# A change to a kernel

A Trainium2 kernel in raw Bass. Each change is traced through the code before it is run; then its result is given, and at the end why.

## The inputs

From the reference program:

~~~python
kernel_name = 'mk_sandwich_d1_jaxref_r8_128839'
_drawn_inputs = setup_inputs
def setup_inputs(seed: int=0):
    np.random.seed(seed)
    _w = jnp.asarray
    def _L0_attn_setup():
        import jax, jax.numpy as jnp
        import numpy as np
        INFTY_APPROX = 1e+30
        ROTARY_BASE = 10000.0
        ATTN_SCALE = 1.0 / 128.0
        def rope(x):
            T, D = (x.shape[-2], x.shape[-1])
            half = D // 2
            pos = jnp.arange(T, dtype=jnp.float32)[:, None]
            freqs = jnp.power(ROTARY_BASE, -jnp.arange(half, dtype=jnp.float32) / half)[None, :]
            rad = pos * freqs
            cos = jnp.cos(rad).astype(x.dtype)
            sin = jnp.sin(rad).astype(x.dtype)
            even, odd = jnp.split(x, 2, axis=-1)
            r_even = even * cos - odd * sin
            r_odd = even * sin + odd * cos
            return jnp.concatenate([r_even, r_odd], axis=-1)
        key = jax.random.key(seed)
        ks = jax.random.split(key, 5)
        B, T, M, H, D = (2, 256, 256, 16, 128)
        stddev = M ** (-0.5)
        return {'x': jax.random.normal(ks[0], (B, T, M), dtype=jnp.float32), 'wq': stddev * jax.random.normal(ks[1], (M, H, D), dtype=jnp.float32), 'wk': stddev * jax.random.normal(ks[2], (M, H, D), dtype=jnp.float32), 'wv': stddev * jax.random.normal(ks[3], (M, H, D), dtype=jnp.float32), 'wo': stddev * jax.random.normal(ks[4], (H, D, M), dtype=jnp.float32)}
    _L0_attn_in = _L0_attn_setup()
    def _L0_ffn_setup():
        import jax, jax.numpy as jnp
        import numpy as np
        ALPHA = 1.702
        LIMIT = 7.0
        TOP_K = 4
        B, S, H = (1, 128, 256)
        E, D = (16, 256)
        key = jax.random.key(seed)
        ks = jax.random.split(key, 7)
        s = 0.02
        return {'hidden_states': jax.random.normal(ks[0], (B, S, H), dtype=jnp.float32), 'router_weight': jax.random.normal(ks[1], (E, H), dtype=jnp.float32) * s, 'router_bias': jax.random.normal(ks[2], (E,), dtype=jnp.float32) * s, 'gate_up_proj': jax.random.normal(ks[3], (E, H, 2 * D), dtype=jnp.float32) * s, 'gate_up_proj_bias': jax.random.normal(ks[4], (E, 2 * D), dtype=jnp.float32) * s, 'down_proj': jax.random.normal(ks[5], (E, D, H), dtype=jnp.float32) * s, 'down_proj_bias': jax.random.normal(ks[6], (E, H), dtype=jnp.float32) * s}
    _L0_ffn_in = _L0_ffn_setup()
    _d = {'L0_attn_x': _L0_attn_in['x'], 'L0_attn_wq': _L0_attn_in['wq'], 'L0_attn_wk': _L0_attn_in['wk'], 'L0_attn_wv': _L0_attn_in['wv'], 'L0_attn_wo': _L0_attn_in['wo'], 'L0_ffn_router_weight': _L0_ffn_in['router_weight'], 'L0_ffn_router_bias': _L0_ffn_in['router_bias'], 'L0_ffn_gate_up_proj': _L0_ffn_in['gate_up_proj'], 'L0_ffn_gate_up_proj_bias': _L0_ffn_in['gate_up_proj_bias'], 'L0_ffn_down_proj': _L0_ffn_in['down_proj'], 'L0_ffn_down_proj_bias': _L0_ffn_in['down_proj_bias']}
    _x0 = _d['L0_attn_x']
    _d['L0_attn_x'] = jax.random.normal(jax.random.fold_in(jax.random.key(seed), 1), (4, 256, 256), dtype=_x0.dtype)
    del _x0
    return _d
def setup_inputs(seed=0):
    import zlib
    import numpy as np
    out = dict(_drawn_inputs(seed))
    spreads = {}
    factors = {}
    for name, (base, spread) in spreads.items():
        noise = np.random.default_rng([zlib.crc32(name.encode()), seed]).standard_normal(out[name].shape)
        drawn = base * np.exp(spread * noise) if base else spread * noise
        out[name] = jnp.asarray(drawn.astype(out[name].dtype))
    for name, factor in factors.items():
        out[name] = (out[name] * factor).astype(out[name].dtype)
    return out
~~~

## The kernel

This version passes the check below. Parts that the changes do not touch are left out, as marked.

~~~python
from contextlib import ExitStack
import numpy as np
import concourse.bass as bass
from concourse import mybir
F32 = mybir.dt.float32
F32R = mybir.dt.float32r
I32 = mybir.dt.int32
U32 = mybir.dt.uint32
ALU = mybir.AluOpType
ACT = mybir.ActivationFunctionType
AX_X = mybir.AxisListType.X
P = 128
B, T, M = 4, 256, 256
H, D = 16, 128
E, DF, TOP = 16, 256, 4
N = B * T
KM = M // P
TILES = N // P
SLOTS = B * H
LEAD = 4
QR = 3
RAW = 3
EPS = 1e-5
NEG = -1e30
ALPHA, LIMIT = 1.702, 7.0
TILE_MAX = (N * TOP + E * (P - 1)) // P
EARLY = ((N - T) * TOP - E * (P - 1) + P - 1) // P
REGION = N
ROW = M + 32
TOKEN = M + E
BLANK = E * REGION
XG, XT, AR, YR, SUMS, LATE = 9, 2, 3, 5, 3, 3
FILL_STEP = 4
SENTINEL = -3.0e38
FILL = 3.0e38
def block_kernel(nc, x_d, wq_d, wk_d, wv_d, wo_d, rw_d, rb_d, gu_d, gub_d, dn_d, dnb_d,
                 rope_cos_d, rope_sin_d, mask_d, ident_d, out_d):
    ctx = ExitStack()
    with ctx:
        def sb(name, shape, dt=F32):
            return ctx.enter_context(nc.sbuf_tensor(name, shape, dt))
        def sem(name):
            return ctx.enter_context(nc.semaphore(name))
        scopes = [ExitStack()]
        def part(name, shape, dt=F32):
            return scopes[-1].enter_context(nc.sbuf_tensor(name, shape, dt))
# ... lines 47 to 66 left out
        before = sb("before", [P, P])
# ... lines 68 to 72 left out
        earlier = sb("earlier", [P, TILES + 1, E])
# ... lines 74 to 113 left out
        V = part("V", [P, 2, 2, 2 * D])
# ... lines 115 to 155 left out
        rows_d = nc.dram_tensor("rows_d", (BLANK + P, ROW), F32).ap()
        sum_d = [nc.dram_tensor(f"sum{i}_d", (N + P, M), F32).ap() for i in range(SUMS)]
        bank = [ctx.enter_context(nc.psum_tensor(f"bank{i}", [P, 512], F32)) for i in range(8)]
# ... lines 159 to 229 left out
        dve_stat = sem("dve_stat")
# ... lines 231 to 246 left out
        dve_earlier = sem("dve_earlier")
# ... lines 248 to 270 left out
        pe_rank = sem("pe_rank")
# ... lines 272 to 275 left out
        pe_early_count = sem("pe_early_count")
# ... lines 277 to 280 left out
        NORMS = ([("x", u) for u in range(B)] + [n for u in range(B) for n in (("a", u), ("b", u))]
                 + [("moe", u) for u in range(B)])
        APPLIED = [n for n in NORMS if n[0] != "a"]
# ... lines 284 to 292 left out
        DVE_HEADS, DVE_PAIRS = 2, 1
        def qk_split(eng, h):
            if h < DVE_HEADS:
                eng.wait_ge(dve_qk, h + 1)
            else:
                eng.wait_ge(pool_qk, h + 1 - DVE_HEADS)
        def v_split(eng, g):
            if g < DVE_PAIRS:
                eng.wait_ge(dve_v, g + 1)
            else:
                eng.wait_ge(pool_v, g + 1 - DVE_PAIRS)
        LAST = TILE_MAX - LATE
        TWO = LAST - 5
        HOME = [i % SUMS if i < TWO else (TWO + (i - TWO) % 2) % SUMS for i in range(LAST)]
        def added(i):
            return 16 * HOME[:i + 1].count(HOME[i])
        def entry(i, column):
            t, j = (early_table, i) if i < EARLY else (table, i - EARLY)
            return t[0:1, column * P + j:column * P + j + 1]
        block = ctx.enter_context(nc.Block())
        @block.sync
        def _(sp):
            def load_x(u):
                sp.dma_start(x[:, 2 * u:2 * u + 2, :], x_rows[:, 2 * u:2 * u + 2, :]).then_inc(dma_x[u], 16)
            def load_qk(h):
                sp.dma_start(raw_qk[h % RAW][:, 0, :, :], wq_cols[h]).then_inc(dma_qk[h % RAW], 16)
                sp.dma_start(raw_qk[h % RAW][:, 1, :, :], wk_cols[h]).then_inc(dma_qk[h % RAW], 16)
            def load_v(g):
                sp.dma_start(raw_v[:, :, :], wv_cols[g]).then_inc(dma_v, 16)
            def load_o(h):
                sp.dma_start(raw_o[h % 2][:, :], wo_d[h]).then_inc(dma_o[h % 2], 16)
# ... lines 324 to 333 left out
            def load_gu(e):
                sp.dma_start(gu_w[:, e, :, :], gu_rows[e]).then_inc(dma_gu, 16)
            def load_dn(e):
                sp.dma_start(dn_w[:, e, :, :], dn_rows[e]).then_inc(dma_dn, 16)
            def fill_blank(j, n):
                sp.dma_start(blank_rows[:, j:j + n, :], blank[:, :].unsqueeze(1).broadcast_to([P, n, ROW])).then_inc(dma_blank, 16)
            def start_sum(r):
                sp.wait_ge(act_start, r + 1)
                sp.dma_start(sum_rows[0][:, 2 * r:2 * r + 2, :], started[:, :, :]).then_inc(dma_start, 16)
            for h in range(RAW, H):
# ... lines 344 to 348 left out
                if h == 4:
# ... lines 350 to 352 left out
                    sp.dma_start(dnb[:, :], dnb_d).then_inc(dma_small, 16)
                if h % 2 == 0 and h >= 6:
                    v_split(sp, h // 2 - 2)
                    load_v(h // 2 - 1)
# ... lines 357 to 386 left out
            def load_rows(i):
                row = sp.value_load(entry(i, 1), min_val=0, max_val=BLANK)
                if i >= XG:
                    sp.wait_ge(dma_sum[HOME[i - XG]], added(i - XG))
                sp.dma_start(xg[:, i % XG, :], rows_d[bass.ds(row, P), :]).then_inc(dma_xg[i % XG], 16)
# ... lines 392 to 429 left out
        def _(pool):
            pool.memset(minus_half[:, :], -0.5).then_inc(pool_const, 1)
            pool.wait_ge(pool_const, 1)
            def power(kind, u):
                n = NORMS.index((kind, u))
                cols = slice(2 * n, 2 * n + 2)
                pool.wait_ge(dve_var, n + 1)
                pool.tensor_tensor(rstd[:, cols], var_eps[:, cols], minus_half[:, :], ALU.pow).then_inc(pool_rstd, 1)
                pool.wait_ge(pool_rstd, n + 1)
                pool.tensor_tensor(shift[:, cols], minus_mean[:, cols], rstd[:, cols], ALU.mult).then_inc(pool_shift, 1)
            def low(out, raw, high, ready, n, done):
                pool.wait_ge(ready, n)
                pool.tensor_tensor(out, raw, high.bitcast(F32), ALU.subtract).then_inc(done, 1)
            def low_qk(h):
                low(qk_l[:, h, :, :, :], raw_qk[h % RAW][:, :, :, :], qk_h[:, h, :, :, :], act_qk, h + 1, pool_qk)
            def low_v(g):
                low(wv_l[:, g, :, :], raw_v[:, :, :], wv_h[:, g, :, :], act_wv, g + 1, pool_v)
            def low_o(h):
                low(wo_l[:, h, :], raw_o[h % 2][:, :], wo_h[:, h, :], dve_wo, h + 1, pool_o)
            def times_sine(n):
                pool.wait_ge(act_swap, n + 1)
                v = by_sin[:, n % 2, :].rearrange("p (b t) -> p b t", b=2)
                pool.tensor_tensor(v, v, rope_sin[:, :].unsqueeze(1).broadcast_to([P, 2, T]), ALU.mult).then_inc(pool_sin, 1)
            def scatter(t, k):
                pool.indirect_dma_start(out=rows_d, out_offset=bass.IndirectOffsetOnAxis(
                    ap=slot_of[:, t, k:k + 1].bitcast(U32), axis=0), in_=xrow[:, t, :], in_offset=None).then_inc(dma_scatter, 16)
            def may_scatter(r):
                pool.wait_ge(act_norm, B + r + 1)
                pool.wait_ge(dve_route, r + 1)
                pool.wait_ge(dve_slot, r + 1)
# ... lines 460 to 496 left out
            for n in range(SLOTS):
                b, h = n // H, n % H
                if b == 0 and h >= 1 and h + 5 < H:
                    low_qk(h + 5)
                if n + LEAD < SLOTS:
                    times_sine(n + LEAD)
                if b == 0:
                    if h + 1 < H:
                        low_o(h + 1)
                    if h % 2 == 1 and h // 2 + 2 < H // 2:
                        low_v(h // 2 + 2)
                    if h in (1, 2, 3):
# ... lines 509 to 538 left out
            def add_rows(i):
                pool.wait_ge(act_y, i + 1)
                if i >= SUMS:
                    pool.wait_ge(dma_sum[HOME[i]], added(i) - 16)
                pool.indirect_dma_start(out=sum_d[HOME[i]], out_offset=bass.IndirectOffsetOnAxis(
                    ap=xg[:, i % XG, TOKEN:TOKEN + 1].bitcast(U32), axis=0), in_=y[:, i % YR, :], in_offset=None,
                    compute_op=ALU.add).then_inc(dma_sum[HOME[i]], 16)
# ... lines 546 to 562 left out
        def _(sc):
            def copy(out, in_):
                return sc.activation(out, in_, ACT.Copy)
            def high_qk(h):
                sc.wait_ge(dma_qk[h % RAW], 32 * (h // RAW) + 32)
                copy(qk_h[:, h, :, :, :], raw_qk[h % RAW][:, :, :, :]).then_inc(act_qk, 1)
            def high_v(g):
                sc.wait_ge(dma_v, 16 * g + 16)
                copy(wv_h[:, g, :, :], raw_v[:, :, :]).then_inc(act_wv, 1)
            def swap(n):
                sc.wait_ge(pe_qk, n + 1)
                if n >= 2:
                    sc.wait_ge(dve_rope, n - 1)
                copy(by_sin[0:64, n % 2, :], ps_qk[n % 2][64:128, :])
                copy(by_sin[64:128, n % 2, :], ps_qk[n % 2][0:64, :]).then_inc(act_swap, 1)
            def softmax_exp(n):
                sc.wait_ge(dve_max, n + 1)
                if n >= 2:
                    sc.wait_ge(pe_pT, n - 1)
                for i, (lo, hi) in enumerate([(0, P), (P, P + T)]):
                    e = sc.activation(prob[:, n % 2, lo:hi], score[:, n % 2, lo:hi], ACT.Exp,
                                      bias=row_bias[:, n % 2, i:i + 1], scale=-1.0,
                                      accum_out=row_sum[:, n % 2, i:i + 1])
                e.then_inc(act_exp, 1)
            def values(m):
                sc.wait_ge(pe_v, m + 1)
                if m >= 2:
                    sc.wait_ge(pe_oT, 2 * m - 2)
                copy(V[:, m % 2, :, :], ps_v[:, :].rearrange("p (s c) -> p s c", s=2)).then_inc(act_v, 1)
            def oT_high(n):
                sc.wait_ge(pe_oT, n + 1)
                if n >= 2:
                    sc.wait_ge(pe_r, n - 1)
                copy(oT_h[:, n % 2, :], ps_oT[:, 0:T]).then_inc(act_oT, 1)
            def probT_out(n):
                sc.wait_ge(pe_pT, n + 1)
                copy(probT[:, :], ps_pT[:, 0:P + T]).then_inc(act_pT, 1)
            def normalise(kind, u, out, src, each_tile=None):
                n = NORMS.index((kind, u))
                sc.wait_ge(pool_shift, n + 1)
                for i in range(2):
                    m = sc.activation(out[:, 2 * u + i, :], src[:, 2 * u + i, :], ACT.Identity,
                                      bias=shift[:, 2 * n + i:2 * n + i + 1], scale=rstd[:, 2 * n + i:2 * n + i + 1])
                    if each_tile is not None:
                        m.then_inc(each_tile, 1)
                if each_tile is None:
                    m.then_inc(act_norm, 1)
            def shift_x(u):
                n = NORMS.index(("a", u))
                sc.wait_ge(pool_shift, n + 1)
                for i in range(2):
                    m = sc.activation(x[:, 2 * u + i, :], x[:, 2 * u + i, :], ACT.Identity, bias=shift[:, 2 * n + i:2 * n + i + 1])
                m.then_inc(act_x, 1)
            def xT_high(b):
                sc.wait_ge(pe_xT, b + 1)
                if b >= 2:
                    sc.wait_ge(pe_qk, H * (b - 1))
                    sc.wait_ge(pe_v, H // 2 * (b - 1))
                copy(xT_h[:, b % 2, :, :], ps_spare[b - 1][:, :].rearrange("p (k t) -> p k t", k=KM)).then_inc(act_xT, 1)
            def moeT_out(r):
                sc.wait_ge(pe_moeT, r + 1)
                if r:
                    sc.wait_ge(pe_logits, r)
                copy(xT[:, :, :], ps_moeT[r][:, :].rearrange("p (k t) -> p k t", k=KM)).then_inc(act_moeT, 1)
            def expo_out(r):
                sc.wait_ge(dve_shifted, r + 1)
                if r:
                    sc.wait_ge(dve_route, r)
                sc.activation(expo[:, :, :], shifted[:, :, :], ACT.Exp).then_inc(act_small, 1)
            def routeT_out(r):
                sc.wait_ge(pe_routeT, r + 1)
                if r:
                    sc.wait_ge(pe_start, r)
                copy(routeT[:, :], ps_routeT[r][0:E, 0:2 * P]).then_inc(act_routeT, 1)
            def start_out(r):
                sc.wait_ge(pe_start, r + 1)
                if r:
                    sc.wait_ge(dma_start, 16 * r)
                copy(started[:, :, :], ps_start[r][:, :].rearrange("p (s m) -> p s m", s=2)).then_inc(act_start, 1)
            def load_table(function, c):
                sc.wait_ge(dma_ident, 16)
                sc.activation(idle[:, c:c + 1], ident[:, 0:1], function)
            def xgT_out(i):
                sc.wait_ge(pe_xgT, i + 1)
                if i >= XT:
                    sc.wait_ge(pe_gu, i - XT + 1)
                copy(xgT[:, i % XT, :, :], ps_x[i % 2][:, 0:KM * P].rearrange("p (k t) -> p k t", k=KM)).then_inc(act_xgT, 1)
            def gelu(i):
                sc.wait_ge(dve_gate, i + 1)
                if i >= 2:
                    sc.wait_ge(dve_act, i - 1)
                sc.activation(glu[:, i % 2, :, :], gate[:, i % 2, :, :], ACT.Gelu_apprx_sigmoid).then_inc(act_glu, 1)
            def place_gu(i):
                e = sc.value_load(entry(i, 0), min_val=0, max_val=E - 1)
                if i >= 2:
                    sc.wait_ge(pe_gu, i - 1)
                copy(gu_now[:, i % 2, 1, :, :], gu_w[:, bass.ds(e, 1), 1, :].rearrange("p o (d s) -> p (o s) d", s=2)).then_inc(act_gu, 1)
                return e
            def weigh(i, e):
                sc.wait_ge(pe_y, i + 1)
                if i >= LAST:
                    sc.activation(late_h[:, i - LAST, :], ps_out[i][:, 0:M], ACT.Copy,
                                  scale=xg[:, i % XG, bass.ds(e + M, 1)]).then_inc(act_y, 1)
                    return
                if i >= YR:
                    sc.wait_ge(dma_sum[HOME[i - YR]], added(i - YR))
                sc.activation(y[:, i % YR, :], ps_out[i][:, 0:M], ACT.Copy,
                              scale=xg[:, i % XG, bass.ds(e + M, 1)]).then_inc(act_y, 1)
# ... lines 671 to 692 left out
            for n in range(SLOTS):
                b, h = n // H, n % H
                if n % 2 == 0 and n:
                    values(n // 2)
                if n + LEAD < SLOTS:
                    swap(n + LEAD)
                probT_out(n)
                if b == 0:
                    if h + 6 < H:
                        high_qk(h + 6)
                    if h % 2 == 0 and h // 2 + 2 < H // 2:
                        high_v(h // 2 + 2)
                    if h in (4, 5, 6):
                        normalise("x", h - 3, xn, x)
                if b < B - 1 and h == 9:
                    xT_high(b + 1)
                if b >= 1:
# ... lines 710 to 733 left out
            def place_tile(i):
                experts[i] = place_gu(i)
                xgT_out(i)
# ... lines 737 to 780 left out
            def shift_result(u):
                n = NORMS.index(("moe", u))
                sc.wait_ge(pool_shift, n + 1)
                sc.wait_ge(dve_out, u + 1)
                for i in range(2):
                    sc.activation(sum_b[:, 2 * u + i, :], sum_b[:, 2 * u + i, :], ACT.Identity,
                                  bias=shift[:, 2 * n + i:2 * n + i + 1]).then_inc(act_moe, 1)
# ... lines 788 to 792 left out
        def _(dve):
            steps = [0]
            def chain(ins):
                steps[0] += 1
                ins.then_inc(dve_stat, 1)
                dve.wait_ge(dve_stat, steps[0])
# ... lines 799 to 812 left out
            def xT_low(b, ps):
                dve.wait_ge(act_xT, b + 1)
                dve.tensor_tensor(xT_l[:, b % 2, :, :], ps[:, :].rearrange("p (k t) -> p k t", k=KM),
                                  xT_h[:, b % 2, :, :].bitcast(F32), ALU.subtract).then_inc(dve_xT, 1)
            def cosine(n):
                dve.wait_ge(act_swap, n + 1)
                v = ps_qk[n % 2][:, :].rearrange("p (b t) -> p b t", b=2)
                dve.tensor_tensor(v, v, rope_cos[:, :].unsqueeze(1).broadcast_to([P, 2, T]), ALU.mult).then_inc(dve_cos, 1)
            def rotate(n):
                dve.wait_ge(pool_sin, n + 1)
                dve.wait_ge(dve_cos, n + 1)
                if n >= QR:
                    dve.wait_ge(pe_s, n - QR + 1)
                dve.tensor_tensor(qkT[:, n % QR, :, :].rearrange("p w t -> p (w t)"), ps_qk[n % 2][:, :], by_sin[:, n % 2, :],
                                  ALU.add).then_inc(dve_rope, 1)
            def row_max(n):
                dve.wait_ge(pe_s, n + 1)
                if n >= 2:
                    dve.wait_ge(act_exp, n - 1)
                dve.memset(row_sum[:, n % 2, :], 0.0)
                for i, (lo, hi) in enumerate([(0, P), (P, P + T)]):
                    m = dve.tensor_tensor_reduce(score[:, n % 2, lo:hi], ps_s[:, lo:hi], mask[:, P:T] if i == 0 else mask[:, :],
                                                 -1.0 / D, FILL, ALU.add, ALU.min, row_bias[:, n % 2, i:i + 1])
                m.then_inc(dve_max, 1)
            def normalise_prob(n):
                dve.wait_ge(act_exp, n + 1)
                dve.reciprocal(row_rec[:, n % 2, :], row_sum[:, n % 2, :]).then_inc(dve_rec, 1)
                dve.wait_ge(dve_rec, n + 1)
                for i, (lo, hi) in enumerate([(0, P), (P, P + T)]):
                    m = dve.tensor_scalar(prob[:, n % 2, lo:hi], prob[:, n % 2, lo:hi], row_rec[:, n % 2, i:i + 1],
                                          None, ALU.mult)
                m.then_inc(dve_norm, 1)
            def oT_low(n):
                dve.wait_ge(act_oT, n + 1)
                dve.tensor_tensor(oT_l[:, n % 2, :], ps_oT[:, 0:T], oT_h[:, n % 2, :].bitcast(F32),
                                  ALU.subtract).then_inc(dve_oT, 1)
            def attn_stats(r):
                dve.wait_ge(pe_r, H * (r + 1))
                row_stats(ps_r[r % 2][:, :].rearrange("p (s m) -> p s m", s=2), "a", r, 0)
            def residual(r):
                n = NORMS.index(("a", r))
                dve.wait_ge(pool_rstd, n + 1)
                for i in range(2):
                    m = dve.scalar_tensor_tensor(out=x[:, 2 * r + i, :], in0=ps_r[r % 2][:, i * M:(i + 1) * M],
                                                 scalar=rstd[:, 2 * n + i:2 * n + i + 1], in1=x[:, 2 * r + i, :],
                                                 op0=ALU.mult, op1=ALU.add)
                m.then_inc(dve_taken, 1)
                dve.wait_ge(dve_taken, r + 1)
                row_stats(x, "b", r)
            def small_tables():
                dve.wait_ge(pe_small, 1)
                small = ps_spare[0]
                dve.tensor_copy(gate_bias[:, :], small[:, 0:2 * E])
                dve.tensor_scalar(up_bias[:, :], small[:, 2 * E:4 * E], 1.0, None, ALU.add)
                dve.tensor_copy(rwT[:, :, :], small[:, 4 * E:6 * E].rearrange("p (k e) -> p k e", k=KM)).then_inc(dve_small, 1)
# ... lines 868 to 891 left out
            def share(r):
                tiles = slice(2 * r, 2 * r + 2)
                dve.wait_ge(act_small, r + 1)
                chain(dve.tensor_tensor(weight[:, :, :], expo[:, :, :], chosen[:, tiles, :], ALU.mult))
                chain(dve.tensor_reduce(wsum[:, tiles], weight[:, :, :], AX_X, ALU.add))
                chain(dve.reciprocal(wrec[:, tiles], wsum[:, tiles]))
                dve.wait_ge(pool_table, 12)
                dve.tensor_tensor(xrow[:, tiles, M:M + E], weight[:, :, :], wrec[:, tiles].unsqueeze(2).broadcast_to([P, 2, E]),
                                  ALU.mult).then_inc(dve_route, 1)
            def place(r):
                tiles = slice(2 * r, 2 * r + 2)
                dve.wait_ge(pe_rank, r + 1)
                chain(dve.tensor_tensor(slots[:, :, :], ps_rank[r].rearrange("p (t e) -> p t e", e=E),
                                        first_slot[:, :].unsqueeze(1).broadcast_to([P, 2, E]), ALU.add))
                chain(dve.tensor_tensor(slots[:, :, :], slots[:, :, :], chosen[:, tiles, :], ALU.mult))
                for t in range(2):
                    m = dve.max(top_slots[:, t, :], slots[:, t, :])
                chain(m)
                dve.tensor_scalar(slot_of[:, tiles, :], top_slots[:, :, 0:TOP], -1.0, None, ALU.add).then_inc(dve_slot, 1)
            def count_early():
                dve.wait_ge(pe_early_count, 1)
                dve.tensor_tensor(over[:, :, :], ps_early_count.unsqueeze(2).broadcast_to([P, E, 8]),
                                  full_edge[:, :].unsqueeze(1).broadcast_to([P, E, 8]), ALU.is_ge).then_inc(dve_early_over, 1)
                dve.wait_ge(dve_early_over, 1)
                chain(dve.tensor_reduce(full[:, :], over[:, :, :], AX_X, ALU.add))
                chain(dve.tensor_tensor(below[:, :, :], full[:, :].unsqueeze(1).broadcast_to([P, E, E]), up_to[:, :, :], ALU.mult))
                chain(dve.tensor_reduce(end_of[:, :], below[:, :, :], AX_X, ALU.add))
                dve.tensor_tensor(before_end[:, :], full[:, :], end_of[:, :], ALU.subtract)
            def plan_early():
                dve.tensor_scalar(skip[:, :], full[:, :], -float(P), float(REGION), ALU.mult, ALU.add)
                chain(dve.tensor_scalar(passed[:, :], end_of[:, :], tile_no[:, 0:1], None, ALU.is_le))
                chain(dve.tensor_tensor(skipped[:, :], passed[:, :], skip[:, :], ALU.mult))
                dve.tensor_reduce(plan[:, 2:3], passed[:, :], AX_X, ALU.add)
                chain(dve.tensor_reduce(plan[:, 3:4], skipped[:, :], AX_X, ALU.add))
                dve.tensor_scalar(plan[:, 0:1], plan[:, 2:3], float(E - 1), None, ALU.min)
                chain(dve.scalar_tensor_tensor(out=plan[:, 1:2], in0=tile_no[:, 0:1], scalar=float(P), in1=plan[:, 3:4],
                                               op0=ALU.mult, op1=ALU.add))
                dve.tensor_scalar(plan[:, 1:2], plan[:, 1:2], float(BLANK), None, ALU.min).then_inc(dve_early_plan, 1)
            def leave_out_early():
                chain(dve.tensor_scalar(before_end[:, :], before_end[:, :], float(EARLY), 0.0, ALU.add, ALU.max))
                chain(dve.tensor_tensor(done[:, :], before_end[:, :], full[:, :], ALU.min))
                dve.tensor_tensor(hop[:, 0:E - 1], done[:, 1:E], done[:, 0:E - 1], ALU.subtract)
                dve.tensor_scalar(hop[:, E - 1:E], done[:, E - 1:E], -1.0, None, ALU.mult)
                chain(dve.tensor_scalar(base[:, 1:2], done[:, 0:1], float(P), None, ALU.mult))
                dve.scalar_tensor_tensor(out=base[:, 0:1], in0=tile_no[:, 0:1], scalar=float(P), in1=base[:, 1:2],
                                         op0=ALU.mult, op1=ALU.add)
                chain(dve.tensor_scalar(hop[:, :], hop[:, :], float(P), float(REGION), ALU.mult, ALU.add))
            def early_table_out():
                dve.wait_ge(pe_early_table, 1)
                dve.tensor_copy(early_table[0:1, 0:2 * P], ps_early_table[0:1, 0:2 * P]).then_inc(dve_early_table, 1)
# ... lines 942 to 958 left out
            def table_out():
                dve.wait_ge(pe_table, 1)
                dve.tensor_copy(table[0:1, 0:2 * P], ps_table[0:1, 0:2 * P]).then_inc(dve_table, 1)
            def low_qk(h):
                dve.wait_ge(act_qk, h + 1)
                dve.tensor_tensor(qk_l[:, h, :, :, :], raw_qk[h % RAW][:, :, :, :], qk_h[:, h, :, :, :].bitcast(F32),
                                  ALU.subtract).then_inc(dve_qk, 1)
            def low_v(g):
                dve.wait_ge(act_wv, g + 1)
                dve.tensor_tensor(wv_l[:, g, :, :], raw_v[:, :, :], wv_h[:, g, :, :].bitcast(F32), ALU.subtract).then_inc(dve_v, 1)
            def high_o(h):
                dve.wait_ge(dma_o[h % 2], 16 * (h // 2) + 16)
                dve.tensor_copy(wo_h[:, h, :], raw_o[h % 2][:, :]).then_inc(dve_wo, 1)
            def place_gu(i):
                e = dve.value_load(entry(i, 0), min_val=0, max_val=E - 1)
                if i >= 2:
                    dve.wait_ge(pe_gu, i - 1)
                dve.tensor_copy(gu_now[:, i % 2, 0, :, :],
                                gu_w[:, bass.ds(e, 1), 0, :].rearrange("p o (d s) -> p (o s) d", s=2)).then_inc(dve_gu, 1)
                return e
# ... lines 979 to 992 left out
            def gated(i):
                dve.wait_ge(act_glu, i + 1)
                dve.wait_ge(dve_up, i + 1)
                if i >= AR:
                    dve.wait_ge(pe_y, i - AR + 1)
                dve.scalar_tensor_tensor(out=act[:, i % AR, :, :], in0=up[:, i % 2, :, :], scalar=1.0 + LIMIT,
                                         in1=glu[:, i % 2, :, :], op0=ALU.min, op1=ALU.mult).then_inc(dve_act, 1)
# ... lines 1000 to 1020 left out
            for n in range(SLOTS):
# ... lines 1022 to 1044 left out
                if b == B - 1:
# ... lines 1046 to 1051 left out
                    if h == 13:
                        early_table_out()
                if b < B - 1 and h == 10:
                    xT_low(b + 1, ps_spare[b])
                if n + 2 < SLOTS:
# ... lines 1057 to 1098 left out
            def token_rows():
                dve.wait_ge(dma_token, 16 * LATE)
                dve.tensor_copy(token[:, :], late_token[:, :, 0]).then_inc(dve_token, 1)
                dve.wait_ge(dve_token, 1)
                dve.tensor_tensor(from_end[:, :, :], full_edge[:, :].unsqueeze(1).broadcast_to([P, LATE, TILES]),
                                  token[:, :].unsqueeze(2).broadcast_to([P, LATE, TILES]), ALU.subtract).then_inc(dve_token, 1)
                dve.wait_ge(dve_token, 2)
            def which_token(j, u):
                tiles = slice(2 * u, 2 * u + 2)
                dve.tensor_tensor(turn[:, j, tiles, :], from_end[:, j, tiles].unsqueeze(2).broadcast_to([P, 2, P]),
                                  countdown[:, :].unsqueeze(1).broadcast_to([P, 2, P]), ALU.is_equal).then_inc(dve_turn, 1)
            def late_low(j, e):
                i = LAST + j
                dve.wait_ge(act_y, i + 1)
                dve.scalar_tensor_tensor(out=late_l[:, j, :], in0=ps_out[i][:, 0:M], scalar=xg[:, i % XG, bass.ds(e + M, 1)],
                                         in1=late_h[:, j, :].bitcast(F32), op0=ALU.mult, op1=ALU.subtract).then_inc(dve_late, 1)
# ... lines 1115 to 1127 left out
            def add_two(u):
                dve.wait_ge(dma_first[u // 2], 16)
                dve.wait_ge(dma_second[u], 16)
                tiles = slice(2 * u, 2 * u + 2)
                dve.tensor_tensor(sum_a[:, tiles, :], sum_a[:, tiles, :], sum_b[:, tiles, :], ALU.add).then_inc(dve_two, 1)
            for u in range(4):
                add_two(u)
            def finish(u):
                n = NORMS.index(("moe", u))
                dve.wait_ge(pool_rstd, n + 1)
                dve.wait_ge(act_x, u + 1)
                for i in range(2):
                    m = dve.scalar_tensor_tensor(out=sum_b[:, 2 * u + i, :], in0=ps_sum[u][:, i * M:(i + 1) * M],
                                                 scalar=rstd[:, 2 * n + i:2 * n + i + 1], in1=x[:, 2 * u + i, :],
                                                 op0=ALU.mult, op1=ALU.add)
                m.then_inc(dve_out, 1)
# ... lines 1144 to 1150 left out
        def _(pe):
            def product(out, pairs, first=True, last=True):
                terms = [t for lh, ll, rh, rl in pairs for t in ((lh, rh), (lh, rl), (ll, rh))]
                for i, (lhs, rhs) in enumerate(terms):
                    m = pe.matmul(out, lhs, rhs, start=first and i == 0, stop=last and i == len(terms) - 1,
                                  skip_group_check=not (first and last))
                return m
            def qk_chunk(n):
                b, h = n // H, n % H
                if b == 0:
                    qk_split(pe, h)
                if h == 0:
                    pe.wait_ge(dve_xT, b + 1)
                if n >= 2:
                    pe.wait_ge(dve_rope, n - 1)
                for w in range(2):
                    m = product(ps_qk[n % 2][:, w * T:(w + 1) * T],
                                [(qk_h[:, h, w, k, :], qk_l[:, h, w, k, :], xT_h[:, b % 2, k, :], xT_l[:, b % 2, k, :])
                                 for k in range(KM)])
                m.then_inc(pe_qk, 1)
            def v_half(m, s):
                b, g = m // (H // 2), m % (H // 2)
                if s == 0:
                    if b == 0:
                        v_split(pe, g)
                    if m:
                        pe.wait_ge(act_v, m)
                    if g == 0:
                        pe.wait_ge(dve_xT, b + 1)
                cols = slice(s * P, (s + 1) * P)
                v = product(ps_v[:, s * T:(s + 1) * T], [(xT_h[:, b % 2, k, cols], xT_l[:, b % 2, k, cols], wv_h[:, g, k, :], wv_l[:, g, k, :])
                                                         for k in range(KM)])
                if s == 1:
                    v.then_inc(pe_v, 1)
            def scores(n):
                pe.wait_ge(dve_rope, n + 1)
                if n:
                    pe.wait_ge(dve_max, n)
                pe.matmul(ps_s[:, 0:P], qkT[:, n % QR, 0, 0:P], qkT[:, n % QR, 1, 0:P], start=True, stop=True)
                pe.matmul(ps_s[:, P:P + T], qkT[:, n % QR, 0, P:T], qkT[:, n % QR, 1, :],
                          start=True, stop=True).then_inc(pe_s, 1)
            def turn_prob(n):
                pe.wait_ge(dve_norm, n + 1)
                if n:
                    pe.wait_ge(act_pT, n)
                for i in range(3):
                    m = pe.transpose(ps_pT[:, i * P:(i + 1) * P], prob[:, n % 2, i * P:(i + 1) * P], ident[:, :])
                m.then_inc(pe_pT, 1)
            def weigh_values(n):
                a, v = n % 2, n // 2 % 2
                pe.wait_ge(act_pT, n + 1)
                pe.wait_ge(act_v, n // 2 + 1)
                if n:
                    pe.wait_ge(dve_oT, n)
                pe.matmul(ps_oT[:, 0:T], V[:, v, 0, a * D:(a + 1) * D], probT[:, 0:T], start=True, stop=False,
                          skip_group_check=True)
                pe.matmul(ps_oT[:, P:T], V[:, v, 1, a * D:(a + 1) * D], probT[:, T:T + P], start=False, stop=True,
                          skip_group_check=True).then_inc(pe_oT, 1)
            def output_rows(n):
                b, h = n // H, n % H
                pe.wait_ge(dve_oT, n + 1)
                if b == 0:
                    pe.wait_ge(pool_o, h + 1)
                if b == 1 and h == 0:
                    pe.wait_ge(dve_xT, 2)
                if b >= 2 and h == 0:
                    pe.wait_ge(act_start, b - 1)
                for s in range(2):
                    m = product(ps_r[b % 2][:, s * M:(s + 1) * M],
                                [(oT_h[:, n % 2, s * P:(s + 1) * P], oT_l[:, n % 2, s * P:(s + 1) * P], wo_h[:, h, :], wo_l[:, h, :])],
                                first=(h == 0 and s == 0), last=(h == H - 1))
                m.then_inc(pe_r, 1)
            def turn_rows(u, ps):
                for s in range(2):
                    for k in range(KM):
                        m = pe.transpose(ps[:, k * T + s * P:k * T + (s + 1) * P], xn[:, 2 * u + s, k * P:(k + 1) * P], ident[:, :])
                return m
            def turn_x(b):
                pe.wait_ge(act_norm, APPLIED.index(("x", b)) + 1)
                if b == 1:
                    pe.wait_ge(dve_small, 1)
                else:
                    pe.wait_ge(dve_slot, b - 1)
                turn_rows(b, ps_spare[b - 1]).then_inc(pe_xT, 1)
            def turn_moe(r):
                pe.wait_ge(act_norm, APPLIED.index(("b", r)) + 1)
                pe.wait_ge(dve_taken, r + 1)
                turn_rows(r, ps_moeT[r]).then_inc(pe_moeT, 1)
            def small_tables():
                pe.wait_ge(dma_small, 64)
                small = ps_spare[0]
                for s in range(2):
                    rows = gub_rows[:, :].rearrange("q (d s) -> q s d", s=2)[:, s, :]
                    pe.transpose(small[:, s * 2 * E:(s + 1) * 2 * E], rows, ident[0:2 * E, 0:2 * E])
                for k in range(KM):
                    m = pe.transpose(small[:, (4 + k) * E:(5 + k) * E], rw[:, k * P:(k + 1) * P], ident[0:E, 0:E])
                m.then_inc(pe_small, 1)
            def router_logits(r):
                pe.wait_ge(act_moeT, r + 1)
                pe.wait_ge(dve_small, 1)
                if r == B - 1:
                    pe.wait_ge(dve_taken, B)
                for t in range(2):
                    for k in range(KM):
                        m = pe.matmul(ps_logits[r][:, t * E:(t + 1) * E], xT[:, k, t * P:(t + 1) * P], rwT[:, k, :],
                                      start=(k == 0), stop=(k == KM - 1))
                m.then_inc(pe_logits, 1)
            def ranks(r):
                tiles = slice(2 * r, 2 * r + 2)
                pe.wait_ge(pool_table, 12)
                pe.wait_ge(dve_earlier, r + 1)
                pe.matmul(ps_rank[r], before[:, :], chosen[:, tiles, :].rearrange("p t e -> p (t e)"), start=True, stop=False)
                pe.matmul(ps_rank[r], ones[:, :], earlier[:, tiles, :].rearrange("p t e -> p (t e)"),
                          start=False, stop=True).then_inc(pe_rank, 1)
            def early_counts():
                pe.wait_ge(dve_earlier, B - 1)
                pe.matmul(ps_early_count, ones[:, :], earlier[:, TILES - 2, :], start=True, stop=True).then_inc(pe_early_count, 1)
            def early_plan():
                pe.wait_ge(dve_early_plan, 1)
                pe.wait_ge(act_start, B - 1)
                for c in range(2):
                    m = pe.matmul(ps_early_table[0:1, c * P:(c + 1) * P], plan[:, c:c + 1], ident[:, :], start=True, stop=True)
                m.then_inc(pe_early_table, 1)
            def counts():
                pe.wait_ge(dve_earlier, B)
                pe.matmul(ps_count, ones[:, :], earlier[:, TILES, :], start=True, stop=True).then_inc(pe_count, 1)
            def turn_route(r):
                pe.wait_ge(dve_route, r + 1)
                if r == B - 1:
                    pe.wait_ge(dve_chosen, r + 1)
                else:
                    pe.wait_ge(dve_slot, r + 1)
                if r == B - 2:
                    pe.wait_ge(dve_early_over, 1)
                if r < B - 2:
                    pe.wait_ge(dve_xT, r + 3)
                for s in range(2):
                    m = pe.transpose(ps_routeT[r][0:E, s * P:(s + 1) * P], xrow[:, 2 * r + s, M:M + E], ident[:, :])
                m.then_inc(pe_routeT, 1)
            def start_sums(r):
                pe.wait_ge(act_routeT, r + 1)
                for s in range(2):
                    m = pe.matmul(ps_start[r][:, s * M:(s + 1) * M], routeT[:, s * P:(s + 1) * P], dnb[:, :], start=True, stop=True)
                m.then_inc(pe_start, 1)
            def keep_busy(lhs, rhs, count, out=bank[4]):
                for _ in range(count):
                    pe.matmul(out[:, 0:rhs.shape[-1]], lhs, rhs, start=True, stop=True)
            def table_rows():
                pe.wait_ge(dve_plan, 1)
                for c in range(2):
                    m = pe.matmul(ps_table[0:1, c * P:(c + 1) * P], plan[:, c:c + 1], ident[:, :], start=True, stop=True)
                m.then_inc(pe_table, 1)
            def turn_tile(i):
                pe.wait_ge(dma_xg[i % XG], 16 * (i // XG + 1))
                if i >= 2:
                    pe.wait_ge(act_xgT, i - 1)
                for k in range(KM):
                    m = pe.transpose(ps_x[i % 2][:, k * P:(k + 1) * P], xg[:, i % XG, k * P:(k + 1) * P], ident[:, :])
                m.then_inc(pe_xgT, 1)
            def gate_up(i):
                pe.wait_ge(dve_gu, i + 1)
                pe.wait_ge(act_gu, i + 1)
                pe.wait_ge(act_xgT, i + 1)
                if i >= 2:
                    pe.wait_ge(dve_up, i - 1)
                for s in range(2):
                    for r in range(2):
                        for k in range(KM):
                            m = pe.matmul(ps_gu[i % 2][:, (2 * s + r) * P:(2 * s + r + 1) * P],
                                          gu_now[:, i % 2, k, s, r * P:(r + 1) * P],
                                          xgT[:, i % XT, k, :], start=(k == 0), stop=(k == KM - 1))
                m.then_inc(pe_gu, 1)
            def down(i):
                e = pe.value_load(entry(i, 0), min_val=0, max_val=E - 1)
                pe.wait_ge(dve_act, i + 1)
                if i == TILE_MAX - 1:
                    pe.wait_ge(dve_up, i)
                elif i >= 2:
                    pe.wait_ge(act_y, i - 1)
                    if i - 2 >= LAST:
                        pe.wait_ge(dve_late, i - 1 - LAST)
                for r in range(2):
                    m = pe.matmul(ps_out[i][:, 0:M], act[:, i % AR, r, :],
                                  dn_w[:, bass.ds(e, 1), r, :].rearrange("p o m -> p (o m)"),
                                  start=(r == 0), stop=(r == 1))
                m.then_inc(pe_y, 1)
            pe.wait_ge(dve_idle, 1)
            keep_busy(qkT[:, 0, 0, 0:P], qkT[:, 0, :, :].rearrange("p w t -> p (w t)"), 4)
            pe.wait_ge(dma_ident, 16)
            pe.wait_ge(act_norm, 1)
            turn_rows(0, ps_s).then_inc(pe_xT, 1)
            qk_chunk(0)
            qk_chunk(1)
            v_half(0, 0)
            v_half(0, 1)
            qk_chunk(2)
            scores(0)
            qk_chunk(3)
            scores(1)
            for n in range(SLOTS):
                b, h = n // H, n % H
                if n + LEAD < SLOTS:
                    qk_chunk(n + LEAD)
                early = n > SLOTS - LEAD
                if early and n + 2 < SLOTS:
                    scores(n + 2)
                turn_prob(n)
                if n >= 1:
                    output_rows(n - 1)
                if n == SLOTS - 1:
                    pe.wait_ge(dve_early_table, 1)
                    pe.wait_ge(dve_rope, SLOTS)
                    pe.wait_ge(dve_max, SLOTS)
                    turn_tile(0)
                if not early:
                    scores(n + 2)
                if n // 2 + 1 < SLOTS // 2:
                    v_half(n // 2 + 1, n % 2)
                if b == 0 and h == 4:
                    small_tables()
                if b >= 1:
                    if h == 4:
                        turn_moe(b - 1)
                    if h == 5:
                        router_logits(b - 1)
                    if h == 6:
                        if b == B - 1:
                            early_counts()
                        ranks(b - 1)
                if b == B - 1 and h == 12:
                    early_plan()
                if b < B - 1 and h == 8:
                    turn_x(b + 1)
                if b >= 1:
                    if h == (11 if b < B - 1 else 9):
                        turn_route(b - 1)
                    if h == (12 if b < B - 1 else 10):
                        start_sums(b - 1)
                weigh_values(n)
            turn_tile(1)
            gate_up(0)
            output_rows(SLOTS - 1)
            turn_tile(2)
            gate_up(1)
            turn_tile(3)
            gate_up(2)
            gate_up(3)
            pe.wait_ge(dma_dn, 16 * E)
            down(0)
            down(1)
            turn_moe(B - 1)
            turn_tile(4)
            router_logits(B - 1)
            down(2)
            turn_tile(5)
            counts()
            ranks(B - 1)
            gate_up(4)
            down(3)
            turn_route(B - 1)
            turn_tile(6)
            gate_up(5)
            down(4)
            turn_tile(7)
            gate_up(6)
            table_rows()
            down(5)
            start_sums(B - 1)
            turn_tile(8)
            gate_up(7)
            down(6)
            gate_up(8)
            down(7)
            pe.wait_ge(dve_table, 1)
            turn_tile(EARLY)
            for i in range(EARLY, TILE_MAX + 2):
                if i + 1 < TILE_MAX:
                    turn_tile(i + 1)
                if i < TILE_MAX:
                    gate_up(i)
                if i > EARLY:
                    down(i - 2)
            def add_late(u, j, first=False):
                pe.wait_ge(dve_turn, 4 * j + u + 1)
                pe.wait_ge(dve_late, j + 1)
                for s in range(2):
                    for rows in (late_h, late_l):
                        pe.matmul(ps_sum[u][:, s * M:(s + 1) * M], turn[:, j, 2 * u + s, :], rows[:, j, :],
                                  start=first and s == 0 and rows is late_h, stop=False, skip_group_check=True)
            def add_sum(u, rows, last=False):
                for s in range(2):
                    m = pe.matmul(ps_sum[u][:, s * M:(s + 1) * M], ident[:, :], rows[:, 2 * u + s, :], start=False,
                                  stop=last and s == 1, skip_group_check=True)
                return m
            pe.wait_ge(act_xgT, TILE_MAX)
            for j in range(LATE - 1):
                for u in range(4):
                    add_late(u, j, first=j == 0)
            for u in range(4):
                add_late(u, LATE - 1)
                pe.wait_ge(dve_two, u + 1)
                add_sum(u, sum_a)
                pe.wait_ge(dma_third[u], 16)
                add_sum(u, sum_c, last=True).then_inc(pe_sum, 1)
_INS = ["L0_attn_x", "L0_attn_wq", "L0_attn_wk", "L0_attn_wv", "L0_attn_wo", "L0_ffn_router_weight", "L0_ffn_router_bias",
        "L0_ffn_gate_up_proj", "L0_ffn_gate_up_proj_bias", "L0_ffn_down_proj", "L0_ffn_down_proj_bias"]
def _tables():
    half = D // 2
    freqs = np.power(np.float32(10000.0), -np.arange(half, dtype=np.float32) / np.float32(half)).astype(np.float32)
    rad = (freqs[:, None] * np.arange(T, dtype=np.float32)[None, :]).astype(np.float32)
    cos, sin = np.cos(rad).astype(np.float32), np.sin(rad).astype(np.float32)
    mask = np.zeros((P, T), np.float32)
    mask[:, P:] = np.where(np.arange(P)[None, :] > np.arange(P)[:, None], np.float32(NEG), np.float32(0.0))
    return {
        "rope_cos": np.concatenate([cos, cos], 0),
        "rope_sin": np.concatenate([-sin, sin], 0),
        "causal_mask": mask,
        "identity": np.eye(P, dtype=np.float32),
    }
def kernel(**inputs):
    import concourse.bacc as bacc
    from concourse.bass_utils import run_bass_kernel_spmd
    nc = bacc.Bacc("TRN2", target_bir_lowering=False, num_devices=1)
    arrays, args = {}, []
    given = {name: np.ascontiguousarray(inputs[name]) for name in _INS}
    for name, a in {**given, **_tables()}.items():
        arrays[f"in_{name}_dram"] = a
        args.append(nc.dram_tensor(f"in_{name}_dram", a.shape, mybir.dt.from_np(a.dtype), kind="ExternalInput").ap())
    args.append(nc.dram_tensor("out_0_dram", (B, T, M), F32, kind="ExternalOutput").ap())
    block_kernel(nc, *args)
    r = run_bass_kernel_spmd(nc, [arrays], core_ids=[0])
    return r.results[0]["out_0_dram"]
~~~

## The check

Each version is built for the chip and then run in the instruction-level simulator with its race detector on. The run must end, and the outputs must be finite and agree with the reference within bounds. A version can fail by a data race, a semaphore race, a deadlock, NaN or inf, wrong values, a read of memory that it has not written, or a refusal by the build. The simulator fills memory that was never written with NaN and refuses most reads of bytes that still belong to an earlier tile.

## Change 1, to the kernel above

~~~diff
--- before.py
+++ after.py
@@ -1355,8 +1355,10 @@
                 if early and n + 2 < SLOTS:
                     scores(n + 2)
                 turn_prob(n)
-                if n >= 1:
-                    output_rows(n - 1)
+                if b >= 1 and h == 7:
+                    if b == B - 1:
+                        early_counts()
+                    ranks(b - 1)
                 if n == SLOTS - 1:
                     pe.wait_ge(dve_early_table, 1)
                     pe.wait_ge(dve_rope, SLOTS)
@@ -1366,6 +1368,8 @@
                     scores(n + 2)
                 if n // 2 + 1 < SLOTS // 2:
                     v_half(n // 2 + 1, n % 2)
+                if n >= 1:
+                    output_rows(n - 1)
                 if b == 0 and h == 4:
                     small_tables()
                 if b >= 1:
@@ -1373,10 +1377,6 @@
                         turn_moe(b - 1)
                     if h == 5:
                         router_logits(b - 1)
-                    if h == 6:
-                        if b == B - 1:
-                            early_counts()
-                        ranks(b - 1)
                 if b == B - 1 and h == 12:
                     early_plan()
                 if b < B - 1 and h == 8:
~~~

### Trace

1. Hunks, in order.
   - Hunk 1 removes `output_rows(n - 1)` after `turn_prob(n)`. In its place it puts `early_counts()` (b = 3) and `ranks(b - 1)` at `h == 7`. These touch `ps_rank[r]`, `ps_early_count`, `pe_rank`, `pe_early_count`.
   - Hunk 2 puts `output_rows(n - 1)` after `scores(n + 2)` and `v_half(...)`. It touches `ps_r[b%2]`, `oT_h/oT_l`, `pe_r`.
   - Hunk 3 removes the `h == 6` copies of `early_counts` and `ranks`. No increment is added or dropped: each still runs as often, in the same relative order.

2. `output_rows` against its operands. It waits `dve_oT >= n + 1` for its own n and reads `oT_h[:, n % 2]`. The next writer of that slot, `oT_high(n)`, has `sc.wait_ge(pe_r, n - 1)`, which counts through `output_rows(n - 2)`. Counts: oT_high(2) waits pe_r 1, which is output_rows(0), issued in trip 1 before weigh_values(1), whereas pe_oT 3 comes from weigh_values(2). The order holds. `oT_low(n)` follows `act_oT`, so it is covered too.

3. Can the delayed output_rows deadlock against DVE `attn_stats(r)`, which waits `pe_r >= 16(r+1)`? Take r = 0: output_rows(15) now sits in trip 16 behind turn_prob(16), scores(18), v_half(9, 0). scores(18) needs `dve_rope` 19 and `dve_max` 18. qk_chunk(20), at the top of the same trip, already waited `dve_rope >= 19`. `dve_max` 18 is row_max(17), which the printed `if n + 2 < SLOTS` suggests belongs to DVE trip 15; its body is left out. v_half(9, 0) needs `act_v` 9, which is ACT `values(8)` at the top of trip 16; that needs pe_v 9 (v_half(8, 1), trip 15) and pe_oT 14. None of these printed waits needs pe_r 16.

4. First and middle trips. Trip 1: scores(3) needs rope 4 and max 3; v_half(1, 1) has no wait; output_rows(0) needs dve_oT 1 and pool_o 1. Trip 33: output_rows(32) waits `act_start >= 1`, and start_sums(0) ran in trip 28. Trip 17: output_rows(16) waits dve_xT 2, with xT_low(1) in DVE trip 10. All of these are behind PE in program order.

5. Last trips. At n = 61 and 62 scores precede turn_prob; at n = 63 there are none. In trip 63 `turn_tile(0)` now precedes output_rows(62). It waits `dve_early_table`, `dve_rope` 64, `dve_max` 64, `dma_xg[0]` 16. early_table_out is DVE h = 13, and early_plan is PE h = 12. Could SP's load of tile 0 wait for pe_r 63? The SP lines between are left out; a hang would need exactly such a wait. output_rows(63) still follows turn_tile(0) in the old order, so pe_r 64 cannot be required there.

6. `ps_r` accumulation. The first product into a bank for each b carries start=True only for `h == 0 and s == 0`; the rest do not. That group's program order is unchanged. Does ranks' `start=True` clear a live group? The bank map is left out. The waits place `ps_rank` with the off-duty `ps_r` bank: turn_x waits `dve_slot`, turn_route waits `dve_slot`, and output_rows at b >= 2 waits `act_start`. Live sums at b use `ps_r[b % 2]`, so an `(b - 1) % 2` bank would not be touched. If rank sat in the ps_oT or ps_pT bank, PE program order would still keep the start/accumulate pairs of weigh_values adjacent.

7. ranks against its bank neighbours. `pe.wait_ge(dve_earlier, r + 1)` remains, following the logits read. The next writers are turn_x at h = 8 (waits dve_slot b-1, i.e. place(r) finished) and turn_route at h = 11 or 9 (dve_slot, and `dve_early_over` for r = 2). Trip 7 still precedes both. early_counts reads `earlier[:, TILES - 2, :]` under dve_earlier 3, as before.

8. Can ranks at h = 7 hang? It now follows weigh_values(6), qk_chunk(11) and turn_prob(7) of its batch. Those need oT_low(5), rotate(9) and normalise_prob(7). If DVE executed `place(r)` (wait pe_rank) or `count_early` before normalise_prob(7), the two would block each other. The DVE trip body is left out. turn_x asks for dve_slot only at h = 8, after scores(10), so place could sit in DVE trip 7 after normalise_prob, or early in trip 8. The consumers' timing leaves room; this stays the one open point. Pool's scatter after `dve_slot` raises the same question: rotate(9) needs times_sine(9), Pool trip 5, ahead of any plausible scatter slot.

9. Weighing. No data hazard appears, and every moved read keeps its wait. The riskiest item is ranks behind turn_prob(7), closed only if DVE runs normalise_prob(7) before waiting for pe_rank. Printed lines show no cycle, so a pass is forecast, with deadlock as the main alternative.

Verdict before the run: it passes the check (chance of passing: 75 in 100).

### Result

The version passed the check. It also gave the right result on a Trainium2 chip.

## Why change 1 passed

A near version failed with a data race:

~~~text
PsumBankConflict: PSUM bank conflict (core 0): DVE READ(bank6) and the earlier PE WRITE(bank6) both use PSUM bank 6, partitions 0-31, and nothing orders them: the earlier instruction is PE instruction #1855 and engine DVE is only synchronized with PE instructions through #1840.
Prior Instruction I-10496 :  PE Matmult wait:S[dve_earlier]>=3 out=[dt.float32@bank6_set+64:[[512, 128], [1, 16]]] in=[dt.float32@earlier_set+96:[[144, 128], [1, 16]], dt.float32@ones_set:[[128, 128], [1, 128]]] start_tensor_calc=True stop_tensor_calc=True tile_size=(128, 128) tile_position=(0, 0)  update:S[pe_early_count]++1
[cut]
~~~

From that version to this one:

~~~diff
--- before.py
+++ after.py
@@ -1357,4 +1357,6 @@
                 turn_prob(n)
                 if b >= 1 and h == 7:
+                    if b == B - 1:
+                        early_counts()
                     ranks(b - 1)
                 if n == SLOTS - 1:
@@ -1376,6 +1378,4 @@
                     if h == 5:
                         router_logits(b - 1)
-                    if h == 7 and b == B - 1:
-                        early_counts()
                 if b == B - 1 and h == 12:
                     early_plan()
~~~

The easiest place to break was the PSUM bank shared by rank and early-count results. At `h == 7` with b = 3, `early_counts()` is issued before `ranks(b - 1)`. DVE `place(2)` waits only `pe_rank >= 3` before reading `ps_rank[2]`. That increment sits on the last matmul of `ranks(2)`. The Trainium skill's TensorE page states that matmuls complete in program order, so the wait also covers the earlier early-count matmul. The later `count_early` has its own wait, `dve.wait_ge(pe_early_count, 1)`.

The near version called `ranks(2)` first and `early_counts()` later in the same trip. Then `pe_rank` 3 said nothing about the early-count write. The message shows this: PE #1855, which updates `pe_early_count`, wrote bank6, while DVE was synchronized only through #1840. The DVE instruction is cut; it is likely the `ps_rank[2]` read in `place(2)`. The deciding rule, two engines on one bank and the same partitions need an order, comes from the message and from the PSUM page. The moved `output_rows` keeps its own `dve_oT`, `pool_o`, `dve_xT` and `act_start` waits.

The trace in hindsight. The forecast was right. Steps 2 to 4 decided the `output_rows` move by sound counts. Step 1 noted "in the same relative order" for `early_counts` and `ranks`, but no step used it: the DVE read under `pe_rank` was never set against the early-count write. Step 7 treated that matmul only through its input wait `dve_earlier`. Step 5 is false in "At n = 61 and 62 scores precede turn_prob": `n + 2 < SLOTS` admits only n = 61, since 62 + 2 = 64. Step 6 guessed the bank map, and step 8 rested on the left-out DVE trip body. The pass settles the doubts of steps 5 and 8: neither the SP load of tile 0 nor DVE's wait on `pe_rank`, whose trip is not printed, makes a cycle.

To carry over. When matmuls that write one PSUM bank are moved or swapped, check for each reader on another engine that its waits cover, directly or through another engine, every earlier write to that bank on the same partitions, including writes of results it does not read; an increment on a matmul issued after those writes does so.
